# A change to a kernel

A Trainium2 kernel in raw Bass. Each change is traced through the code before it is run; then its result is given, and at the end why.

## The inputs

From the reference program:

~~~python
kernel_name = 'mk_conv_preact_d2_conv_nhwc512_r2_5e03ec'
_drawn_inputs = setup_inputs
def setup_inputs(seed: int=0):
    np.random.seed(seed)
    _w = jnp.asarray
    def _rec_inputs():
        import jax
        import jax.numpy as jnp
        _gk = jax.random.key(seed)
        x = -0.0003929 + 0.9999 * jax.random.normal(jax.random.fold_in(_gk, 1), (8, 32, 32, 256), jnp.float32)
        return x
    x = _rec_inputs()
    def _L0_conv_setup():
        import jax, jax.numpy as jnp
        import numpy as np
        DIM = 256
        NUM_HEADS = 8
        B, NW, W = (8, 32, 32)
        key = jax.random.key(seed)
        k1, k2, k3 = jax.random.split(key, 3)
        x = jax.random.normal(k1, (B, NW, W, DIM), dtype=jnp.float32)
        w_qkv = jax.random.normal(k2, (DIM, 3 * DIM), dtype=jnp.float32) * DIM ** (-0.5)
        w_proj = jax.random.normal(k3, (DIM, DIM), dtype=jnp.float32) * DIM ** (-0.5)
        b_proj = jnp.zeros((DIM,), dtype=jnp.float32)
        return {'x': x, 'w_qkv': w_qkv, 'w_proj': w_proj, 'b_proj': b_proj}
    _L0_conv_all = _L0_conv_setup()
    _L0_conv_in = {k: v for k, v in _L0_conv_all.items() if k in ('w_qkv', 'w_proj', 'b_proj')}
    del _L0_conv_all
    def _L1_conv_setup():
        import jax, jax.numpy as jnp
        import numpy as np
        key = jax.random.key(seed)
        k1, k2, k3, k4, k5 = jax.random.split(key, 5)
        B, H, W, C = (4, 32, 32, 256)
        ratio = 8
        d = C // ratio
        x = jax.random.normal(k1, (B, H, W, C), dtype=jnp.float32)
        Wq = jax.random.normal(k2, (C, d), dtype=jnp.float32) * np.sqrt(2.0 / C)
        Wk = jax.random.normal(k3, (C, d), dtype=jnp.float32) * np.sqrt(2.0 / C)
        Wv = jax.random.normal(k4, (C, C), dtype=jnp.float32) * np.sqrt(2.0 / C)
        gamma = jax.random.normal(k5, (1,), dtype=jnp.float32)
        return {'x': x, 'Wq': Wq, 'Wk': Wk, 'Wv': Wv, 'gamma': gamma}
    _L1_conv_all = _L1_conv_setup()
    _L1_conv_in = {k: v for k, v in _L1_conv_all.items() if k in ('Wq', 'Wk', 'Wv', 'gamma')}
    del _L1_conv_all
    return {'x': x, 'L0_conv_w_qkv': _L0_conv_in['w_qkv'], 'L0_conv_w_proj': _L0_conv_in['w_proj'], 'L0_conv_b_proj': _L0_conv_in['b_proj'], 'L1_conv_Wq': _L1_conv_in['Wq'], 'L1_conv_Wk': _L1_conv_in['Wk'], 'L1_conv_Wv': _L1_conv_in['Wv'], 'L1_conv_gamma': _L1_conv_in['gamma']}
def setup_inputs(seed=0):
    import zlib
    import numpy as np
    out = dict(_drawn_inputs(seed))
    spreads = {'L0_conv_b_proj': (0.0, 0.1)}
    factors = {}
    for name, (base, spread) in spreads.items():
        noise = np.random.default_rng([zlib.crc32(name.encode()), seed]).standard_normal(out[name].shape)
        drawn = base * np.exp(spread * noise) if base else spread * noise
        out[name] = jnp.asarray(drawn.astype(out[name].dtype))
    for name, factor in factors.items():
        out[name] = (out[name] * factor).astype(out[name].dtype)
    return out
~~~

## The kernel

This version passes the check below. Parts that the changes do not touch are left out, as marked.

~~~python
import concourse.bass as bass
from concourse import mybir
from contextlib import ExitStack
F32 = mybir.dt.float32
F16 = mybir.dt.float16
ALU = mybir.AluOpType
ACT = mybir.ActivationFunctionType
X = mybir.AxisListType.X
P = 128
IMAGES, TOKENS, CH = 8, 1024, 256
TILES = TOKENS // P
CT = CH // P
CHUNK = 512
CHUNKS = TOKENS // CHUNK
TPC = CHUNK // P
HEADS, DH = 8, 32
WIN = 32
GROUP = 8
VCOL = CH + 2
EPS = 1e-5
ROW_SCALE = 2.0 ** 15
def nth(b, per, n):
    return b * per + n
def build(nc, x, w_qkv, w_proj, b_proj, wq1, wk1, wv1, gamma, ident_d, group_d, masks_d, out):
    x_v = x.rearrange("b (t y) w c -> b t (y w) c", t=TILES)
    out_v = out.rearrange("b (t y) w c -> b t (y w) c", t=TILES)
    with ExitStack() as ctx:
        def sb(name, shape, dt=F32):
            return ctx.enter_context(nc.sbuf_tensor(name, shape, dt))
        def sem(name):
            return ctx.enter_context(nc.semaphore(name))
# ... lines 32 to 36 left out
        wqkv_h, wqkv_l = sb("wqkv_h", [P, CT, 3 * CH], F16), sb("wqkv_l", [P, CT, 3 * CH], F16)
        wp_h, wp_l = sb("wp_h", [P, CT, CH], F16), sb("wp_l", [P, CT, CH], F16)
        wqk1_h, wqk1_l = sb("wqk1_h", [P, CT, P], F16), sb("wqk1_l", [P, CT, P], F16)
        wv1_h, wv1_l = sb("wv1_h", [P, CT, CH], F16), sb("wv1_l", [P, CT, CH], F16)
# ... lines 41 to 44 left out
        unit = sb("unit", [P, 5])
        unit_inv = sb("unit_inv", [P, 5])
# ... lines 47 to 56 left out
        a_nh, a_nl = sb("a_nh", [P, CT, TOKENS], F16), sb("a_nl", [P, CT, TOKENS], F16)
        qkT = sb("qkT", [P, 4, TOKENS])
        v_tok = sb("v_tok", [P, TILES, CH])
# ... lines 60 to 84 left out
        wqkv_f = stage[:, 0:1536].rearrange("p (a n) -> p a n", a=CT)
        wp_f = stage[:, 1536:2048].rearrange("p (a n) -> p a n", a=CT)
        wqk1_f = stage[:, 2048:2304].rearrange("p (a n) -> p a n", a=CT)
        wv1_f = stage[:, 2304:2816].rearrange("p (a n) -> p a n", a=CT)
        weights = [(wqkv_f, wqkv_h, wqkv_l), (wp_f, wp_h, wp_l), (wqk1_f, wqk1_h, wqk1_l), (wv1_f, wv1_h, wv1_l)]
        pa = ctx.enter_context(nc.psum_tensor("pa", [P, 4, CHUNK], F32))
        pb = ctx.enter_context(nc.psum_tensor("pb", [P, 4, CHUNK], F32))
        s_const, s_w, s_chain = sem("s_const"), sem("s_w"), sem("s_chain")
        s_wmax, s_wmaxT, s_diag, s_unit_ps, s_ready = sem("s_wmax"), sem("s_wmaxT"), sem("s_diag"), sem("s_unit_ps"), sem("s_ready")
        s_pool = sem("s_pool")
        a_load = [sem(f"a_load{c}") for c in range(CHUNKS)]
        a_xb = sem("a_xb")
        a_x1 = sem("a_x1")
# ... lines 98 to 101 left out
        a_v = sem("a_v")
        a_qe = sem("a_qe")
        a_ke = sem("a_ke")
        a_ve = sem("a_ve")
        a_max = sem("a_max")
        a_sub = sem("a_sub")
# ... lines 108 to 118 left out
        b_qkl = sem("b_qkl")
# ... lines 120 to 131 left out
        b_eh = sem("b_eh")
# ... lines 133 to 158 left out
        def after(eng, s, value):
            if not (isinstance(value, int) and value <= 0):
                eng.wait_ge(s, value)
        def all_steps(eng, first, second):
            def peeled(half, i):
                half(i, *(0 <= n < IMAGES for n in (i, i - 1, i + 1, i + 2)))
            peeled(second, -2)
            for i in range(-1, 2):
                peeled(first, i)
                peeled(second, i)
            with eng.Fori(2, IMAGES - 3) as i:
                first(i, True, True, True, True)
                second(i, True, True, True, True)
            for i in range(IMAGES - 3, IMAGES + 1):
                peeled(first, i)
                peeled(second, i)
# ... lines 175 to 190 left out
        def _(sp):
            sp.dma_start(ident[:], ident_d).then_inc(s_const, 16)
            def load(b):
                for c in range(CHUNKS):
                    after(sp, n_["a"]["tr"], nth(b, 4, 0))
                    sp.nop(nofuse=True)
                    after(sp, a_xb, nth(b, 1, 0))
                    sp.nop(nofuse=True)
                    src = x_v[b] if isinstance(b, int) else x_v[bass.ds(b, 1)].rearrange("o t p c -> (o t) p c")
                    sp.dma_start(xin[:, c * TPC:(c + 1) * TPC, :],
                                 src[c * TPC:(c + 1) * TPC].rearrange("t p c -> p t c")).then_inc(a_load[c], 16)
            def b_stacks(b):
                sp.wait_ge(b_qkl, nth(b, 2, 2))
                sp.nop(nofuse=True)
                after(sp, b_st, nth(b, 8, 0))
                sp.nop(nofuse=True)
                sp.dma_start(q_stack[0:64, :], qk_hl[0:64, :]).then_inc(b_stack, 16)
                sp.dma_start(k_stack[32:96, :], qk_hl[64:128, :]).then_inc(b_stack, 16)
                sp.dma_start(q_stack[64:96, :], qk_hl[0:32, :]).then_inc(b_stack, 16)
                sp.dma_start(k_stack[0:32, :], qk_hl[64:96, :]).then_inc(b_stack, 16)
            def a_regroup(b):
                sp.wait_ge(a_ol, nth(b, 1, 1))
                sp.nop(nofuse=True)
                after(sp, a_y, nth(b, 4, 0))
                sp.nop(nofuse=True)
                for r in range(4):
                    for s in range(4):
                        sp.dma_start(o_dst[32 * s:32 * s + 32, r], o_src[32 * r:32 * r + 32, s]).then_inc(a_ox, 16)
            def first(i, b, o, m, f):
                for j in range(3):
                    if o: store_pair(sp, i - 1, j)
            def second(i, b, o, m, f):
                if m: a_regroup(i + 1)
                if f and not (isinstance(i, int) and i + 3 >= IMAGES): load(i + 3)
                if m: b_stacks(i + 1)
            load(0)
            sp.dma_start(wp_f, w_proj.rearrange("(a p) n -> p a n", p=P)).then_inc(s_w, 16)
            for n, w in enumerate((wq1, wq1, wk1, wk1)):
                sp.dma_start(wqk1_f[:, :, n * 32:(n + 1) * 32], w.rearrange("(a p) n -> p a n", p=P)).then_inc(s_w, 16)
            all_steps(sp, first, second)
            for j in range(4):
                sp.wait_ge(b_out[j], nth(IMAGES, 16, 0))
        @block.tensor
        def _(pe):
            def transposes(k, b, jobs):
                u = bufs[k]
                for j in jobs:
                    c, ct = divmod(j, CT)
                    if k == "a":
                        bank = j
                        pe.wait_ge(a_load[c], nth(b, 16, 16))
                        after(pe, a_sub, nth(b, 2, 0))
                    else:
                        bank = 2 + j % 2
                        pe.wait_ge(a_x1, nth(b, 4, 2 * (c + 1)))
                        if j < 2:
                            after(pe, b_vl, nth(b, 4, j - 1))
                        else:
                            pe.wait_ge(u["s_xt"], nth(b, 4, j - 1))
                    for t in range(TPC):
                        last = nc.tensor.transpose(u["ps"][:, bank, t * P:(t + 1) * P],
                                                   u["src"][:, c * TPC + t, ct * P:(ct + 1) * P], ident[:])
                    last.then_inc(u["s_tr"], 1)
            def group_mean(k, b):
                u = bufs[k]
                pe.wait_ge(u["s_mv"], nth(b, 2, 2))
                if k == "a":
                    after(pe, b_qkl, nth(b, 2, -2))
                nc.tensor.matmul(pb[:, 2, u["col"]:u["col"] + CT], group_avg[:], u["mv"][:, :, 0], start=True, stop=True).then_inc(u["s_gm"], 1)
            def group_var(k, b):
                u = bufs[k]
                pe.wait_ge(u["s_var"], nth(b, 1, 1))
                nc.tensor.matmul(pb[:, 3, u["col"]:u["col"] + CT], group_avg[:], u["e"][:], start=True, stop=True).then_inc(u["s_gv"], 1)
# ... lines 264 to 269 left out
            def project(out_ap, lhs, wh, wl, cols):
                for ct in range(CT):
                    last = split3(out_ap, (lhs[0][:, ct], lhs[1][:, ct]), (wh[:, ct, cols], wl[:, ct, cols]),
                                  start=(ct == 0), stop=(ct == CT - 1))
                return last
            def a_project_qk(b, c, ds):
                for d in ds:
# ... lines 277 to 281 left out
                    elif d < 2:
                        pe.wait_ge(a_qe, nth(b, 4, d + 1))
                    else:
                        pe.wait_ge(a_ke, nth(b, 4, d - 1))
                    project_T(pa[:, d, :], wqkv_h, wqkv_l, slice(d * P, (d + 1) * P), c, a_nh, a_nl).then_inc(a_qk, 1)
            def a_project_v(b, js):
                for j in js:
                    if j < 2:
                        pe.wait_ge(a_qe, nth(b, 4, 3 + j))
                    else:
                        pe.wait_ge(a_ke, nth(b, 4, 1 + j))
                    for t in range(2):
                        tok = slice((2 * j + t) * P, (2 * j + t + 1) * P)
                        last = project(pa[:, j, t * CH:(t + 1) * CH], (a_nh[:, :, tok], a_nl[:, :, tok]),
                                       wqkv_h, wqkv_l, slice(2 * CH, 3 * CH))
                    last.then_inc(a_v, 1)
            def a_scores(b, c, ts):
                if ts[0] == 0:
                    if c:
                        pe.wait_ge(a_sub, nth(b, 2, c))
                    else:
                        pe.wait_ge(a_qe, nth(b, 4, 4))
                        pe.wait_ge(a_ke, nth(b, 4, 4))
                        pe.wait_ge(a_ve, nth(b, 4, 4))
                    pe.nop(nofuse=True)
                for t in ts:
                    for g in range(2):
                        for w in range(4):
                            n = (c * TPC + t) * 4 + w
                            tok = slice(n * WIN, (n + 1) * WIN)
                            for r in range(4):
                                rows = slice(32 * r, 32 * r + 32)
                                col = (2 * t + g) * WIN
                                last = nc.tensor.matmul(pa[32 * w:32 * w + 32, r, col:col + WIN],
                                                        qkT[rows, g, tok], qkT[rows, 2 + g, tok], start=True, stop=True)
                if ts[-1] == TPC - 1:
                    last.then_inc(a_s, 1)
            def a_output(b, b_next, ts):
                if ts[0] == 0:
                    pe.wait_ge(a_pt, nth(b, 2, 2))
                    pe.nop(nofuse=True)
                    if b_next:
                        pe.wait_ge(n_["a"]["xt"], nth(b, 4, 8))
                        pe.nop(nofuse=True)
                for t in ts:
                    for g in range(2):
                        for r in range(4):
                            h = 4 * g + r
                            blk = (r * 8 + 2 * (t % TPC) + g) * WIN
                            for w in range(4):
                                rows = slice(32 * w, 32 * w + 32)
                                col = (2 * t + g) * WIN
                                last = nc.tensor.matmul(pa[32 * r:32 * r + 32, w, col:col + WIN], v_tok[rows, t, h * DH:(h + 1) * DH],
                                                        pT[rows, t // TPC, blk:blk + WIN], start=True, stop=True)
                if ts[-1] == TILES - 1:
                    last.then_inc(a_o, 1)
            def a_projection(b, b_next, js):
                for j in js:
# ... lines 340 to 349 left out
                    last.then_inc(a_y, 1)
            def b_project_qk(b, c):
                pe.wait_ge(n_["b"]["nl"], nth(b, 4, 2 * c + 2))
                project_T(pb[:, 2 + c, :], wqk1_h, wqk1_l, slice(0, P), c, b_nh, b_nl).then_inc(b_qk, 1)
            def b_project_v(b, f, js):
                for j in js:
# ... lines 356 to 362 left out
                        tok = slice((2 * j + t) * P, (2 * j + t + 1) * P)
                        last = project(pb[:, 2 + j % 2, t * CH:(t + 1) * CH], (b_nh[:, :, tok], b_nl[:, :, tok]), wv1_h, wv1_l, slice(0, CH))
                    last.then_inc(b_v, 1)
            def b_energy(b, it):
                pe.wait_ge(b_stack, nth(b, 64, 64))
                if it == 0:
                    after(pe, b_eh, nth(b, 8, 0))
                else:
                    pe.wait_ge(b_max, nth(b, 8, it))
                for c in range(CHUNKS):
                    last = nc.tensor.matmul(pb[:, c, :], k_stack[0:96, it * P:(it + 1) * P],
                                            q_stack[0:96, c * CHUNK:(c + 1) * CHUNK], start=True, stop=True)
                last.then_inc(b_s, 1)
# ... lines 376 to 381 left out
            def b_energy_T(b, jt):
                if jt == 0:
                    pe.wait_ge(b_rowl, nth(b, 1, 1))
                else:
                    pe.wait_ge(b_eh, nth(b, 8, jt))
                for c in range(CHUNKS):
                    last = nc.tensor.matmul(pb[:, c, :], q_stack[0:98, jt * P:(jt + 1) * P],
                                            k_stack[0:98, c * CHUNK:(c + 1) * CHUNK], start=True, stop=True)
                last.then_inc(b_st, 1)
            def b_output(b, it, b_next, jts=range(TILES)):
                if jts[0] == 0:
                    pe.wait_ge(b_el, nth(b, 8, 8))
                    if it >= 2:
                        pe.wait_ge(b_y, nth(b, 8, it - 1))
                    elif b_next:
                        pe.wait_ge(b_qkl, nth(b, 2, 4))
                    else:
                        pe.wait_ge(b_vl, nth(b, 4, 4))
                rows = slice(it * P, (it + 1) * P)
                for jt in jts:
                    last = split3(pb[:, 2 + it % 2, 0:CH + 1], (e_h[:, jt, rows], e_l[:, jt, rows]),
                                  (v_h[:, jt, 0:CH + 1], v_l[:, jt, 0:CH + 1]), start=(jt == 0), stop=(jt == TILES - 1))
                if jts[-1] == TILES - 1:
                    last.then_inc(b_pv, 1)
            def first(i, b, o, m, f):
                for it in range(3):
                    if o: b_output(i - 1, it, b)
                    if b: b_energy(i, it)
                    if f and it == 0: transposes("a", i + 2, range(4))
                for it in range(3, 7):
                    if o: b_output(i - 1, it, b, range(0, 4))
                    if m: a_output(i + 1, f, (2 * it - 6,))
                    if o: b_output(i - 1, it, b, range(4, 8))
                    if b: b_energy(i, it)
                    if m: a_output(i + 1, f, (2 * it - 5,))
                    if f and it == 4: group_mean("a", i + 2)
                    if f and it == 5: group_var("a", i + 2)
                if b: b_energy(i, 7)
                if o: b_output(i - 1, 7, b)
            def second(i, b, o, m, f):
                if b: b_max_rows(i)
                if b: b_project_v(i, f, (0, 1))
                if b: b_energy_T(i, 0)
                if f: a_project_qk(i + 2, 0, (0, 1))
                if b: b_energy_T(i, 1)
                if b: b_project_v(i, f, (2, 3))
                if b: b_energy_T(i, 2)
                if f: a_project_qk(i + 2, 0, (2, 3))
                if b: b_energy_T(i, 3)
                if m: a_projection(i + 1, f, (0, 1))
                if b: b_energy_T(i, 4)
                if m: a_projection(i + 1, f, (2, 3))
                if m: transposes("b", i + 1, (0, 1))
                if b: b_energy_T(i, 5)
                if f: a_project_qk(i + 2, 1, (0, 1))
                if m: transposes("b", i + 1, (2, 3))
                if b: b_energy_T(i, 6)
                if f: a_project_qk(i + 2, 1, (2, 3))
                if b: b_energy_T(i, 7)
                if f: a_project_v(i + 2, (0, 1, 2))
                if m: group_mean("b", i + 1)
                if f: a_project_v(i + 2, (3,))
                if f: a_scores(i + 2, 0, (0, 1))
                if m: group_var("b", i + 1)
                if f: a_scores(i + 2, 0, (2, 3))
                if m: b_project_qk(i + 1, 0)
                if m: b_project_qk(i + 1, 1)
                if f: a_scores(i + 2, 1, (0, 1))
                if f: a_scores(i + 2, 1, (2, 3))
            pe.wait_ge(s_const, 80)
            first(-2, False, False, False, True)
            pe.wait_ge(s_wmax, 1)
            nc.tensor.transpose(pb[0:5, 0, 0:P], wmax[:], ident[:]).then_inc(s_wmaxT, 1)
            pe.wait_ge(s_diag, 1)
            nc.tensor.matmul(pb[:, 1, 0:5], ones5[:], wmax_diag[:], start=True, stop=True).then_inc(s_unit_ps, 1)
            pe.wait_ge(s_ready, 1)
            all_steps(pe, first, second)
        @block.scalar
        def _(act):
            def copy_T(k, b, jobs):
                u = bufs[k]
                for j in jobs:
                    c, ct = divmod(j, CT)
                    act.wait_ge(u["s_tr"], nth(b, 4, j + 1))
                    nc.scalar.activation(u["xT"][:, ct, c * CHUNK:(c + 1) * CHUNK], u["ps"][:, j if k == "a" else 2 + j % 2, :], ACT.Copy).then_inc(u["s_xt"], 1)
            def normalise(k, b, last):
                u = bufs[k]
                act.wait_ge(u["s_nb"], nth(b, 1, 1))
                for c in range(CHUNKS):
                    for ct in range(CT):
                        j = c * CT + ct
                        if last is not None:
                            act.wait_ge(n_[last[0]]["nl"], nth(last[1], 4, j + 1))
                        if k == "a":
                            src = u["xT"][:, ct, :].rearrange("p (w t k) -> p t w k", w=4, k=WIN)[:, c * TPC:(c + 1) * TPC]
# ... lines 477 to 479 left out
                        nc.scalar.activation(dst, src, ACT.Identity,
                                             scale=u["r"][:, ct:ct + 1], bias=u["nb"][:, ct:ct + 1]).then_inc(u["s_xn"], 1)
            def a_copy_q(b, c):
                for d in range(2):
                    act.wait_ge(a_qk, nth(b, 8, 4 * c + d + 1))
                    after(act, a_s, nth(b, 2, 0))
                    for u in range(2):
                        last = nc.scalar.activation(
                            qkT[:, d, c * CHUNK:(c + 1) * CHUNK].rearrange("p (n s u i) -> p u n s i", s=4, u=2, i=4)[:, u],
                            pa[:, d, :].rearrange("p (n i u s) -> p u n s i", s=4, u=2, i=4)[:, u], ACT.Copy, scale=f_q[:, 0:1])
                    last.then_inc(a_qe, 1)
            def a_copy_v(b, js):
                for j in js:
                    act.wait_ge(a_v, nth(b, 4, j + 1))
                    after(act, a_o, nth(b, 1, 0))
                    nc.scalar.activation(v_tok[:, 2 * j:2 * j + 2, :].rearrange("p t n -> p (t n)"), pa[:, j, :], ACT.Copy).then_inc(a_ve, 1)
            def a_exponential(b, c):
                act.wait_ge(a_sub, nth(b, 2, c + 1))
                nc.scalar.activation(s32[:, c, :], s32[:, c, :], ACT.Exp).then_inc(a_exp, 1)
            def a_out_high(b):
                act.wait_ge(a_o, nth(b, 1, 1))
                after(act, a_ox, nth(b, 256, 0))
                for g in range(2):
                    last = nc.scalar.activation(out_parts(0, g), out_banks(g), ACT.Copy)
                last.then_inc(a_oh, 1)
            def b_qk_high(b):
                for c in range(CHUNKS):
                    act.wait_ge(b_qk, nth(b, 2, c + 1))
                    nc.scalar.activation(qk_h[:, c * CHUNK:(c + 1) * CHUNK], pb[:, 2 + c, :], ACT.Copy).then_inc(b_qkh, 1)
            def b_v_high(b, js):
                for j in js:
                    act.wait_ge(b_v, nth(b, 4, j + 1))
                    after(act, b_pv, nth(b, 8, 0))
                    nc.scalar.activation(v_h[:, 2 * j:2 * j + 2, 0:CH], pb[:, 2 + j % 2, :].rearrange("p (t n) -> p t n", t=2), ACT.Copy).then_inc(b_vh, 1)
# ... lines 514 to 522 left out
            def first(i, b, o, m, f):
                if m: a_exponential(i + 1, 1)
                if f: copy_T("a", i + 2, range(4))
                if f: normalise("a", i + 2, ("b", i) if b else ("a", i + 1) if m else None)
                if m: a_out_high(i + 1)
            def second(i, b, o, m, f):
                if b: b_row_high(i)
                if b: b_v_high(i, (0, 1))
                if b: b_exponential(i, 0)
                if o: store_pair(act, i - 1, 3)
                if f: a_copy_q(i + 2, 0)
                if b: b_exponential(i, 1)
                if b: b_v_high(i, (2, 3))
                for jt in range(2, 5):
                    if b: b_exponential(i, jt)
                if m: copy_T("b", i + 1, (0, 1))
                if b: b_exponential(i, 5)
                if f: a_copy_q(i + 2, 1)
                if m: copy_T("b", i + 1, (2, 3))
                for jt in range(6, 8):
                    if b: b_exponential(i, jt)
                if f: a_copy_v(i + 2, range(4))
                if m: normalise("b", i + 1, ("a", i + 2) if f else ("b", i))
                if f: a_exponential(i + 2, 0)
                if m: b_qk_high(i + 1)
            act.dma_start(group_avg[:], group_d).then_inc(s_const, 16)
            act.dma_start(wqkv_f, w_qkv.rearrange("(a p) n -> p a n", p=P)).then_inc(s_w, 16)
            act.dma_start(wv1_f, wv1.rearrange("(a p) n -> p a n", p=P)).then_inc(s_w, 16)
            act.dma_start(masks[:], masks_d).then_inc(s_const, 16)
            act.dma_start(bias[:], b_proj.rearrange("(o n) -> o n", o=1).broadcast_to([P, CH])).then_inc(s_const, 16)
            act.dma_start(gam[:], gamma.rearrange("(o n) -> o n", o=1).broadcast_to([P, 1])).then_inc(s_const, 16)
            first(-2, False, False, False, True)
            act.wait_ge(s_ready, 1)
            all_steps(act, first, second)
        @block.vector
        def _(dve):
            def stats(k, b):
                u = bufs[k]
                for c in range(CHUNKS):
                    for ct in range(CT):
                        dve.wait_ge(u["s_xt"], nth(b, 4, c * CT + ct + 1))
                        nc.vector.bn_stats(u["st"][:, ct, c, :], u["xT"][:, ct, c * CHUNK:(c + 1) * CHUNK]).then_inc(u["s_bn"], 1)
                dve.wait_ge(u["s_bn"], nth(b, 4, 4))
                dve.nop(nofuse=True)
                for ct in range(CT):
                    nc.vector.bn_aggr(u["mv"][:, ct, :], u["st"][:, ct].rearrange("p c s -> p (c s)")).then_inc(u["s_mv"], 1)
            def group_mean(k, b):
                u = bufs[k]
                dve.wait_ge(u["s_gm"], nth(b, 1, 1))
                nc.vector.tensor_scalar(u["gm"][:], pb[:, 2, u["col"]:u["col"] + CT], -1.0, None, ALU.mult).then_inc(u["s_gmc"], 1)
                dve.wait_ge(u["s_gmc"], nth(b, 1, 1))
                nc.vector.tensor_tensor(u["d"][:], u["mv"][:, :, 0], u["gm"][:], ALU.add).then_inc(u["s_dev"], 1)
                dve.wait_ge(u["s_dev"], nth(b, 1, 1))
                nc.vector.tensor_tensor(u["e"][:], u["d"][:], u["d"][:], ALU.mult).then_inc(u["s_sq"], 1)
                dve.wait_ge(u["s_sq"], nth(b, 1, 1))
                nc.vector.tensor_tensor(u["e"][:], u["e"][:], u["mv"][:, :, 1], ALU.add).then_inc(u["s_var"], 1)
            def group_scale(k, b):
                u = bufs[k]
                dve.wait_ge(u["s_gv"], nth(b, 1, 1))
                nc.vector.tensor_scalar(u["ve"][:], pb[:, 3, u["col"]:u["col"] + CT], EPS, None, ALU.add).then_inc(u["s_ve"], 1)
# ... lines 583 to 590 left out
            def a_copy_k(b, c):
                for d in range(2, 4):
                    dve.wait_ge(a_qk, nth(b, 8, 4 * c + d + 1))
                    after(dve, a_s, nth(b, 2, 0))
                    nc.vector.tensor_copy(qkT[:, d, c * CHUNK:(c + 1) * CHUNK], pa[:, d, :]).then_inc(a_ke, 1)
            heads4 = dict(n=8, k=WIN)
            def a_maximum(b, c):
                dve.wait_ge(a_s, nth(b, 2, c + 1))
                s = pa[:, :, 0:CH].rearrange("p r (n k) -> p r n k", **heads4)
                m = a_rmax[:, c, :].rearrange("p (r n) -> p r n", r=4)
                nc.vector.tensor_reduce(m, s, X, ALU.max).then_inc(a_max, 1)
                dve.wait_ge(a_max, nth(b, 2, c + 1))
                nc.vector.tensor_tensor(s32[:, c, :].rearrange("p (r n k) -> p r n k", r=4, k=WIN), s,
                                        m.unsqueeze(3).broadcast_to([P, 4, 8, WIN]), ALU.subtract).then_inc(a_sub, 1)
            def a_row_sum(b, c):
                dve.wait_ge(a_exp, nth(b, 2, c + 1))
                nc.vector.tensor_reduce(a_rsum[:, c, :], s32[:, c, :].rearrange("p (n k) -> p n k", k=WIN), X, ALU.add).then_inc(a_sum, 1)
                dve.wait_ge(a_sum, nth(b, 2, c + 1))
                nc.vector.reciprocal(a_rinv[:, c, :], a_rsum[:, c, :]).then_inc(a_inv, 1)
            def a_transpose(b, c):
                dve.wait_ge(a_prob, nth(b, 2, c + 1))
                after(dve, a_o, nth(b, 1, 0))
                nc.vector.transpose(pT[:, c, :], s32[:, c, :]).then_inc(a_pt, 1)
            def a_out_low(b):
                dve.wait_ge(a_oh, nth(b, 1, 1))
                for g in range(2):
                    last = nc.vector.tensor_tensor(out_parts(1, g), out_banks(g), out_parts(0, g), ALU.subtract)
                last.then_inc(a_ol, 1)
# ... lines 619 to 633 left out
            def b_v_low(b, js):
                for j in js:
                    dve.wait_ge(b_vh, nth(b, 4, j + 1))
                    nc.vector.tensor_tensor(v_l[:, 2 * j:2 * j + 2, 0:CH], pb[:, 2 + j % 2, :].rearrange("p (t n) -> p t n", t=2),
                                            v_h[:, 2 * j:2 * j + 2, 0:CH], ALU.subtract).then_inc(b_vl, 1)
            def b_maximum(b, it):
                dve.wait_ge(b_s, nth(b, 8, it + 1))
                nc.vector.tensor_reduce(max_neg[:, it:it + 1], pb[:, 0:2, :].rearrange("p a n -> p (a n)"),
                                        X, ALU.max, negate=True).then_inc(b_max, 1)
            def b_duplicate(b):
                dve.wait_ge(b_max, nth(b, 8, 8))
                nc.vector.tensor_scalar(max_dup[:], max_neg[:].unsqueeze(2).broadcast_to([P, TILES, 2]),
                                        1.0 / ROW_SCALE, None, ALU.mult).then_inc(b_dup, 1)
            def b_row_low(b):
                dve.wait_ge(b_rowh, nth(b, 1, 1))
                nc.vector.scalar_tensor_tensor(k_stack[96:98, :], max_row[96:98, :], masks[96:98, 1:2],
                                               pb[96:98, 0:2, :].rearrange("p a n -> p (a n)"), ALU.mult, ALU.add).then_inc(b_rowl, 1)
            def b_exp_low(b, jt):
                dve.wait_ge(b_eh, nth(b, 8, jt + 1))
                nc.vector.tensor_tensor(e_l[:, jt, :], e32[:, jt % 2, :], e_h[:, jt, :], ALU.subtract).then_inc(b_el, 1)
            def b_result(b, it):
                dve.wait_ge(b_copy, nth(b, 4, it // 2 + 1))
                dve.wait_ge(b_pv, nth(b, 8, it + 1))
                nc.vector.reciprocal(y_inv[:, it:it + 1], pb[:, 2 + it % 2, CH:CH + 1]).then_inc(b_yinv, 1)
                dve.wait_ge(b_yinv, nth(b, 8, it + 1))
                nc.vector.tensor_tensor(y_fac[:, it:it + 1], y_inv[:, it:it + 1], f_out[:, 0:1], ALU.mult).then_inc(b_yfac, 1)
                dve.wait_ge(b_yfac, nth(b, 8, it + 1))
                nc.vector.scalar_tensor_tensor(y[:, it, :], pb[:, 2 + it % 2, 0:CH], y_fac[:, it:it + 1], y[:, it, :],
                                               ALU.mult, ALU.add).then_inc(b_y, 1)
            def first(i, b, o, m, f):
                if m: a_maximum(i + 1, 1)
                if m: a_row_sum(i + 1, 0)
                if b: b_maximum(i, 0)
                if o: b_result(i - 1, 0)
                if m: a_row_sum(i + 1, 1)
                if b: b_maximum(i, 1)
                if m: a_transpose(i + 1, 0)
                if o: b_result(i - 1, 1)
                if b: b_maximum(i, 2)
                if m: a_transpose(i + 1, 1)
                if f: stats("a", i + 2)
                if o: b_result(i - 1, 2)
                if b: b_maximum(i, 3)
                if o: b_result(i - 1, 3)
                if b: b_maximum(i, 4)
                if f: group_mean("a", i + 2)
                if o: b_result(i - 1, 4)
                if b: b_maximum(i, 5)
                if f: group_scale("a", i + 2)
                if o: b_result(i - 1, 5)
                if b: b_maximum(i, 6)
                if f: norm_high("a", i + 2)
                if o: b_result(i - 1, 6)
                if b: b_maximum(i, 7)
                if b: b_duplicate(i)
                if m: a_out_low(i + 1)
                if o: b_result(i - 1, 7)
            def second(i, b, o, m, f):
                if b: b_row_low(i)
                if b: b_v_low(i, (0, 1))
                if b: b_exp_low(i, 0)
                if b: b_v_low(i, (2, 3))
                if b: b_exp_low(i, 1)
                if f: a_copy_k(i + 2, 0)
                if b: b_exp_low(i, 2)
                if m: a_residual(i + 1, (0, 1))
                if b: b_exp_low(i, 3)
                if m: a_residual(i + 1, (2, 3))
                if b: b_exp_low(i, 4)
                if b: b_exp_low(i, 5)
                if f: a_copy_k(i + 2, 1)
                if m: stats("b", i + 1)
                if b: b_exp_low(i, 6)
                if b: b_exp_low(i, 7)
                if m: group_mean("b", i + 1)
                if m: group_scale("b", i + 1)
                if m: norm_high("b", i + 1)
                if f: a_maximum(i + 2, 0)
                if m: b_qk_low(i + 1)
            chain = [0]
            def link(ins):
                chain[0] += 1
                ins.then_inc(s_chain, 1)
                dve.wait_ge(s_chain, chain[0])
            first(-2, False, False, False, True)
            dve.wait_ge(s_const, 80)
            dve.wait_ge(s_w, 112)
            for n, w in enumerate((wqkv_f, wp_f, wqk1_f[:, :, 0:32], wqk1_f[:, :, 64:96], wv1_f)):
# ... lines 722 to 726 left out
            link(nc.vector.memset(ones5[:], 1.0))
            nc.vector.tensor_scalar(wmax_diag[:], ident[0:5, 0:5], wmax_all[:, 0:1], None, ALU.mult).then_inc(s_diag, 1)
            dve.wait_ge(s_unit_ps, 1)
            link(nc.vector.tensor_copy(unit[:], pb[:, 1, 0:5]))
            link(nc.vector.reciprocal(unit_inv[:], unit[:]))
            link(nc.vector.scalar_tensor_tensor(f_q[:], unit[:, 0:1], DH ** -0.5, unit[:, 0:1], ALU.mult, ALU.mult))
            link(nc.vector.tensor_tensor(f_proj[:], unit[:, 0:1], unit[:, 1:2], ALU.mult))
            link(nc.vector.tensor_tensor(f_energy[:], unit[:, 2:3], unit[:, 3:4], ALU.mult))
            link(nc.vector.tensor_tensor(f_out[:], unit[:, 4:5], gam[:], ALU.mult))
            for w, n in ((wqkv_f, 0), (wp_f, 1), (wqk1_f[:, :, 0:64], 2), (wqk1_f[:, :, 64:128], 3), (wv1_f, 4)):
                link(nc.vector.tensor_scalar(w, w, unit_inv[:, n:n + 1], None, ALU.mult))
            for f, h, l in weights:
                link(nc.vector.tensor_copy(h[:], f))
            for f, h, l in weights:
                last = nc.vector.tensor_tensor(l[:], f, h[:], ALU.subtract)
            dve.wait_ge(s_pool, 5)
            last.then_inc(s_ready, 1)
            all_steps(dve, first, second)
        @block.gpsimd
        def _(pool):
            def rstd(k, b):
                u = bufs[k]
                pool.wait_ge(u["s_ve"], nth(b, 1, 1))
                nc.gpsimd.tensor_tensor(u["r"][:], u["ve"][:], minus_half[:], ALU.pow).then_inc(u["s_r"], 1)
                pool.wait_ge(u["s_r"], nth(b, 1, 1))
                nc.gpsimd.tensor_tensor(u["nb"][:], u["gm"][:], u["r"][:], ALU.mult).then_inc(u["s_nb"], 1)
            def norm_low(k, b):
                u = bufs[k]
                for c in range(CHUNKS):
                    for ct in range(CT):
                        j = c * CT + ct
                        cols = slice(c * CHUNK, (c + 1) * CHUNK)
                        pool.wait_ge(u["s_nh"], nth(b, 4, j + 1))
                        nc.gpsimd.tensor_tensor(u["nl"][:, ct, cols], u["xn"][:, j, :], u["nh"][:, ct, cols], ALU.subtract).then_inc(u["s_nl"], 1)
            def add_bias(b):
                for c in range(CHUNKS):
                    pool.wait_ge(a_load[c], nth(b, 16, 16))
                after(pool, a_x1, nth(b, 4, 0))
                nc.gpsimd.tensor_tensor(xb[:], xin[:], bias[:].unsqueeze(1).broadcast_to([P, TILES, CH]), ALU.add).then_inc(a_xb, 1)
            def a_probabilities(b, c):
                pool.wait_ge(a_inv, nth(b, 2, c + 1))
                v = s32[:, c, :].rearrange("p (n k) -> p n k", k=WIN)
                nc.gpsimd.tensor_tensor(v, v, a_rinv[:, c, :].unsqueeze(2).broadcast_to([P, 32, WIN]), ALU.mult).then_inc(a_prob, 1)
            def b_keep(b, j):
                pool.wait_ge(a_x1, nth(b, 4, j + 1))
                after(pool, b_out[j], nth(b, 16, 0))
                pool.nop(nofuse=True)
                nc.gpsimd.tensor_copy(y[:, 2 * j:2 * j + 2, :], x1[:, 2 * j:2 * j + 2, :]).then_inc(b_copy, 1)
            def first(i, b, o, m, f):
                if m: a_probabilities(i + 1, 0)
                if m: a_probabilities(i + 1, 1)
                if b: b_keep(i, 0)
                if f: rstd("a", i + 2)
                if f: norm_low("a", i + 2)
                for j in (1, 2):
                    if b: b_keep(i, j)
            def second(i, b, o, m, f):
                if b: b_keep(i, 3)
                if f: add_bias(i + 2)
                if m: rstd("b", i + 1)
                if m: norm_low("b", i + 1)
            nc.gpsimd.memset(q_stack[96:128, :], ROW_SCALE).then_inc(s_pool, 1)
            pool.wait_ge(s_pool, 1)
            nc.gpsimd.memset(k_stack[96:128, :], 0.0).then_inc(s_pool, 1)
            pool.wait_ge(s_pool, 2)
            nc.gpsimd.memset(v_h[:, :, CH:VCOL], 1.0).then_inc(s_pool, 1)
            nc.gpsimd.memset(v_l[:, :, CH:VCOL], 0.0).then_inc(s_pool, 1)
            nc.gpsimd.memset(minus_half[:], -0.5).then_inc(s_pool, 1)
            pool.wait_ge(s_pool, 5)
            pool.wait_ge(s_const, 80)
            first(-2, False, False, False, True)
            all_steps(pool, first, second)
_INS = ["x", "L0_conv_w_qkv", "L0_conv_w_proj", "L0_conv_b_proj", "L1_conv_Wq", "L1_conv_Wk", "L1_conv_Wv", "L1_conv_gamma"]
def kernel(**inputs):
# ... lines 801 to 813 left out
    args = [nc.dram_tensor(name, a.shape, _mybir.dt.from_np(a.dtype), kind="ExternalInput").ap() for name, a in arrays.items()]
    out = nc.dram_tensor("out_0", (IMAGES, 32, 32, CH), _mybir.dt.float32, kind="ExternalOutput").ap()
# ... lines 816 to 819 left out
~~~

## The check

Each version is built for the chip and then run in the instruction-level simulator with its race detector on. The run must end, and the outputs must be finite and agree with the reference within bounds. A version can fail by a data race, a semaphore race, a deadlock, NaN or inf, wrong values, a read of memory that it has not written, or a refusal by the build. The simulator fills memory that was never written with NaN and refuses most reads of bytes that still belong to an earlier tile.

## Change 1, to the kernel above

~~~diff
--- before.py
+++ after.py
@@ -86,11 +86,14 @@
         wp_f = stage[:, 1536:2048].rearrange("p (a n) -> p a n", a=CT)
         wqk1_f = stage[:, 2048:2304].rearrange("p (a n) -> p a n", a=CT)
         wv1_f = stage[:, 2304:2816].rearrange("p (a n) -> p a n", a=CT)
-        weights = [(wqkv_f, wqkv_h, wqkv_l), (wp_f, wp_h, wp_l), (wqk1_f, wqk1_h, wqk1_l), (wv1_f, wv1_h, wv1_l)]
+        scaled = [(wqkv_f, wqkv_h[:], wqkv_l[:], 0), (wp_f, wp_h[:], wp_l[:], 1),
+                  (wqk1_f[:, :, 0:64], wqk1_h[:, :, 0:64], wqk1_l[:, :, 0:64], 2),
+                  (wqk1_f[:, :, 64:128], wqk1_h[:, :, 64:128], wqk1_l[:, :, 64:128], 3), (wv1_f, wv1_h[:], wv1_l[:], 4)]
         pa = ctx.enter_context(nc.psum_tensor("pa", [P, 4, CHUNK], F32))
         pb = ctx.enter_context(nc.psum_tensor("pb", [P, 4, CHUNK], F32))
         s_const, s_w, s_chain = sem("s_const"), sem("s_w"), sem("s_chain")
         s_wmax, s_wmaxT, s_diag, s_unit_ps, s_ready = sem("s_wmax"), sem("s_wmaxT"), sem("s_diag"), sem("s_unit_ps"), sem("s_ready")
+        s_unit, s_high = sem("s_unit"), sem("s_high")
         s_pool = sem("s_pool")
         a_load = [sem(f"a_load{c}") for c in range(CHUNKS)]
         a_xb = sem("a_xb")
@@ -223,10 +226,10 @@
                 if m: a_regroup(i + 1)
                 if f and not (isinstance(i, int) and i + 3 >= IMAGES): load(i + 3)
                 if m: b_stacks(i + 1)
-            load(0)
             sp.dma_start(wp_f, w_proj.rearrange("(a p) n -> p a n", p=P)).then_inc(s_w, 16)
             for n, w in enumerate((wq1, wq1, wk1, wk1)):
                 sp.dma_start(wqk1_f[:, :, n * 32:(n + 1) * 32], w.rearrange("(a p) n -> p a n", p=P)).then_inc(s_w, 16)
+            load(0)
             all_steps(sp, first, second)
             for j in range(4):
                 sp.wait_ge(b_out[j], nth(IMAGES, 16, 0))
@@ -286,35 +289,36 @@
                     project_T(pa[:, d, :], wqkv_h, wqkv_l, slice(d * P, (d + 1) * P), c, a_nh, a_nl).then_inc(a_qk, 1)
             def a_project_v(b, js):
                 for j in js:
-                    if j < 2:
-                        pe.wait_ge(a_qe, nth(b, 4, 3 + j))
+                    if j == 0:
+                        pe.wait_ge(a_qe, nth(b, 4, 4))
+                    elif j == 1:
+                        pe.wait_ge(a_ke, nth(b, 4, 4))
                     else:
-                        pe.wait_ge(a_ke, nth(b, 4, 1 + j))
-                    for t in range(2):
-                        tok = slice((2 * j + t) * P, (2 * j + t + 1) * P)
-                        last = project(pa[:, j, t * CH:(t + 1) * CH], (a_nh[:, :, tok], a_nl[:, :, tok]),
+                        pe.wait_ge(a_ve, nth(b, 4, j - 1))
+                    for t in range(2 * j, 2 * j + 2):
+                        tok = slice(t * P, (t + 1) * P)
+                        last = project(pa[:, t % 4, CH:2 * CH], (a_nh[:, :, tok], a_nl[:, :, tok]),
                                        wqkv_h, wqkv_l, slice(2 * CH, 3 * CH))
                     last.then_inc(a_v, 1)
-            def a_scores(b, c, ts):
+            def a_scores(b, ts):
                 if ts[0] == 0:
-                    if c:
-                        pe.wait_ge(a_sub, nth(b, 2, c))
-                    else:
-                        pe.wait_ge(a_qe, nth(b, 4, 4))
-                        pe.wait_ge(a_ke, nth(b, 4, 4))
-                        pe.wait_ge(a_ve, nth(b, 4, 4))
+                    pe.wait_ge(a_qe, nth(b, 4, 4))
+                    pe.wait_ge(a_ke, nth(b, 4, 4))
+                    pe.nop(nofuse=True)
+                if ts[0] == TPC:
+                    pe.wait_ge(a_ve, nth(b, 4, 4))
                     pe.nop(nofuse=True)
                 for t in ts:
                     for g in range(2):
                         for w in range(4):
-                            n = (c * TPC + t) * 4 + w
+                            n = t * 4 + w
                             tok = slice(n * WIN, (n + 1) * WIN)
                             for r in range(4):
                                 rows = slice(32 * r, 32 * r + 32)
                                 col = (2 * t + g) * WIN
                                 last = nc.tensor.matmul(pa[32 * w:32 * w + 32, r, col:col + WIN],
                                                         qkT[rows, g, tok], qkT[rows, 2 + g, tok], start=True, stop=True)
-                if ts[-1] == TPC - 1:
+                if ts[-1] % TPC == TPC - 1:
                     last.then_inc(a_s, 1)
             def a_output(b, b_next, ts):
                 if ts[0] == 0:
@@ -404,20 +408,22 @@
                 if jts[-1] == TILES - 1:
                     last.then_inc(b_pv, 1)
             def first(i, b, o, m, f):
-                for it in range(3):
-                    if o: b_output(i - 1, it, b)
+                for it in range(4):
+                    if o: b_output(i - 1, it, b, range(0, 4))
+                    if m and it == 0: a_scores(i + 1, (6,))
+                    if o: b_output(i - 1, it, b, range(4, 8))
+                    if m and it == 0: a_scores(i + 1, (7,))
                     if b: b_energy(i, it)
-                    if f and it == 0: transposes("a", i + 2, range(4))
-                for it in range(3, 7):
+                    if f and it == 1: transposes("a", i + 2, range(4))
+                for it in range(4, 8):
+                    if b and it == 7: b_energy(i, it)
                     if o: b_output(i - 1, it, b, range(0, 4))
-                    if m: a_output(i + 1, f, (2 * it - 6,))
+                    if m: a_output(i + 1, f, (2 * it - 8,))
                     if o: b_output(i - 1, it, b, range(4, 8))
-                    if b: b_energy(i, it)
-                    if m: a_output(i + 1, f, (2 * it - 5,))
+                    if m: a_output(i + 1, f, (2 * it - 7,))
+                    if b and it < 7: b_energy(i, it)
                     if f and it == 4: group_mean("a", i + 2)
                     if f and it == 5: group_var("a", i + 2)
-                if b: b_energy(i, 7)
-                if o: b_output(i - 1, 7, b)
             def second(i, b, o, m, f):
                 if b: b_max_rows(i)
                 if b: b_project_v(i, f, (0, 1))
@@ -438,23 +444,21 @@
                 if b: b_energy_T(i, 6)
                 if f: a_project_qk(i + 2, 1, (2, 3))
                 if b: b_energy_T(i, 7)
-                if f: a_project_v(i + 2, (0, 1, 2))
-                if m: group_mean("b", i + 1)
-                if f: a_project_v(i + 2, (3,))
-                if f: a_scores(i + 2, 0, (0, 1))
-                if m: group_var("b", i + 1)
-                if f: a_scores(i + 2, 0, (2, 3))
-                if m: b_project_qk(i + 1, 0)
-                if m: b_project_qk(i + 1, 1)
-                if f: a_scores(i + 2, 1, (0, 1))
-                if f: a_scores(i + 2, 1, (2, 3))
+                for j in range(4):
+                    if f: a_project_v(i + 2, (j,))
+                    if m and j == 0: group_mean("b", i + 1)
+                    if m and j == 1: group_var("b", i + 1)
+                    if f: a_scores(i + 2, (j,))
+                for c in range(CHUNKS):
+                    if m: b_project_qk(i + 1, c)
+                    if f: a_scores(i + 2, (TPC + c,))
             pe.wait_ge(s_const, 80)
-            first(-2, False, False, False, True)
             pe.wait_ge(s_wmax, 1)
             nc.tensor.transpose(pb[0:5, 0, 0:P], wmax[:], ident[:]).then_inc(s_wmaxT, 1)
             pe.wait_ge(s_diag, 1)
             nc.tensor.matmul(pb[:, 1, 0:5], ones5[:], wmax_diag[:], start=True, stop=True).then_inc(s_unit_ps, 1)
-            pe.wait_ge(s_ready, 1)
+            first(-2, False, False, False, True)
+            pe.wait_ge(s_ready, 2)
             all_steps(pe, first, second)
         @block.scalar
         def _(act):
@@ -492,7 +496,8 @@
                 for j in js:
                     act.wait_ge(a_v, nth(b, 4, j + 1))
                     after(act, a_o, nth(b, 1, 0))
-                    nc.scalar.activation(v_tok[:, 2 * j:2 * j + 2, :].rearrange("p t n -> p (t n)"), pa[:, j, :], ACT.Copy).then_inc(a_ve, 1)
+                    v_in = pa[:, 2 * j % 4:2 * j % 4 + 2, CH:2 * CH]
+                    nc.scalar.activation(v_tok[:, 2 * j:2 * j + 2, :], v_in, ACT.Copy).then_inc(a_ve, 1)
             def a_exponential(b, c):
                 act.wait_ge(a_sub, nth(b, 2, c + 1))
                 nc.scalar.activation(s32[:, c, :], s32[:, c, :], ACT.Exp).then_inc(a_exp, 1)
@@ -541,8 +546,9 @@
                 if m: copy_T("b", i + 1, (2, 3))
                 for jt in range(6, 8):
                     if b: b_exponential(i, jt)
-                if f: a_copy_v(i + 2, range(4))
+                if f: a_copy_v(i + 2, (0, 1))
                 if m: normalise("b", i + 1, ("a", i + 2) if f else ("b", i))
+                if f: a_copy_v(i + 2, (2, 3))
                 if f: a_exponential(i + 2, 0)
                 if m: b_qk_high(i + 1)
             act.dma_start(group_avg[:], group_d).then_inc(s_const, 16)
@@ -551,8 +557,10 @@
             act.dma_start(masks[:], masks_d).then_inc(s_const, 16)
             act.dma_start(bias[:], b_proj.rearrange("(o n) -> o n", o=1).broadcast_to([P, CH])).then_inc(s_const, 16)
             act.dma_start(gam[:], gamma.rearrange("(o n) -> o n", o=1).broadcast_to([P, 1])).then_inc(s_const, 16)
+            act.wait_ge(s_unit, 1)
+            for w, h, l, u in scaled:
+                nc.scalar.activation(h, w, ACT.Copy, scale=unit_inv[:, u:u + 1]).then_inc(s_high, 1)
             first(-2, False, False, False, True)
-            act.wait_ge(s_ready, 1)
             all_steps(act, first, second)
         @block.vector
         def _(dve):
@@ -596,7 +604,7 @@
             heads4 = dict(n=8, k=WIN)
             def a_maximum(b, c):
                 dve.wait_ge(a_s, nth(b, 2, c + 1))
-                s = pa[:, :, 0:CH].rearrange("p r (n k) -> p r n k", **heads4)
+                s = pa[:, :, c * CH:(c + 1) * CH].rearrange("p r (n k) -> p r n k", **heads4)
                 m = a_rmax[:, c, :].rearrange("p (r n) -> p r n", r=4)
                 nc.vector.tensor_reduce(m, s, X, ALU.max).then_inc(a_max, 1)
                 dve.wait_ge(a_max, nth(b, 2, c + 1))
@@ -686,11 +694,12 @@
                 if o: b_result(i - 1, 6)
                 if b: b_maximum(i, 7)
                 if b: b_duplicate(i)
-                if m: a_out_low(i + 1)
                 if o: b_result(i - 1, 7)
             def second(i, b, o, m, f):
                 if b: b_row_low(i)
-                if b: b_v_low(i, (0, 1))
+                if b: b_v_low(i, (0,))
+                if m: a_out_low(i + 1)
+                if b: b_v_low(i, (1,))
                 if b: b_exp_low(i, 0)
                 if b: b_v_low(i, (2, 3))
                 if b: b_exp_low(i, 1)
@@ -704,8 +713,8 @@
                 if f: a_copy_k(i + 2, 1)
                 if m: stats("b", i + 1)
                 if b: b_exp_low(i, 6)
+                if m: group_mean("b", i + 1)
                 if b: b_exp_low(i, 7)
-                if m: group_mean("b", i + 1)
                 if m: group_scale("b", i + 1)
                 if m: norm_high("b", i + 1)
                 if f: a_maximum(i + 2, 0)
@@ -715,7 +724,6 @@
                 chain[0] += 1
                 ins.then_inc(s_chain, 1)
                 dve.wait_ge(s_chain, chain[0])
-            first(-2, False, False, False, True)
             dve.wait_ge(s_const, 80)
             dve.wait_ge(s_w, 112)
             for n, w in enumerate((wqkv_f, wp_f, wqk1_f[:, :, 0:32], wqk1_f[:, :, 64:96], wv1_f)):
@@ -728,17 +736,17 @@
             nc.vector.tensor_scalar(wmax_diag[:], ident[0:5, 0:5], wmax_all[:, 0:1], None, ALU.mult).then_inc(s_diag, 1)
             dve.wait_ge(s_unit_ps, 1)
             link(nc.vector.tensor_copy(unit[:], pb[:, 1, 0:5]))
-            link(nc.vector.reciprocal(unit_inv[:], unit[:]))
+            nc.vector.reciprocal(unit_inv[:], unit[:]).then_inc(s_unit, 1)
             link(nc.vector.scalar_tensor_tensor(f_q[:], unit[:, 0:1], DH ** -0.5, unit[:, 0:1], ALU.mult, ALU.mult))
             link(nc.vector.tensor_tensor(f_proj[:], unit[:, 0:1], unit[:, 1:2], ALU.mult))
             link(nc.vector.tensor_tensor(f_energy[:], unit[:, 2:3], unit[:, 3:4], ALU.mult))
             link(nc.vector.tensor_tensor(f_out[:], unit[:, 4:5], gam[:], ALU.mult))
-            for w, n in ((wqkv_f, 0), (wp_f, 1), (wqk1_f[:, :, 0:64], 2), (wqk1_f[:, :, 64:128], 3), (wv1_f, 4)):
-                link(nc.vector.tensor_scalar(w, w, unit_inv[:, n:n + 1], None, ALU.mult))
-            for f, h, l in weights:
-                link(nc.vector.tensor_copy(h[:], f))
-            for f, h, l in weights:
-                last = nc.vector.tensor_tensor(l[:], f, h[:], ALU.subtract)
+            for n, (w, h, l, u) in enumerate(scaled):
+                dve.wait_ge(s_high, n + 1)
+                last = nc.vector.scalar_tensor_tensor(l, w, unit_inv[:, u:u + 1], h, ALU.mult, ALU.subtract)
+                if n == 0:
+                    last.then_inc(s_ready, 1)
+            first(-2, False, False, False, True)
             dve.wait_ge(s_pool, 5)
             last.then_inc(s_ready, 1)
             all_steps(dve, first, second)
~~~

### Trace

1. The diff, in order.
 - `weights` becomes `scaled`: five slices of `stage`, f16 high and low parts, and unit columns 0 to 4.
 - New semaphores `s_unit` and `s_high`.
 - SP issues `load(0)` after the weight DMAs.
 - `a_project_v`: output moves to `pa[:, t % 4, CH:2 * CH]`; waits on `a_qe`, `a_ke`, `a_ve`.
 - `a_scores`: tiles 0 to 7 fill columns 0:512 of all four `pa` banks; the `a_sub` wait goes, and the `a_ve` wait moves to tile 4.
 - PE `first`: scores 6 and 7 enter, transposes move to `it == 1`, `a_output` spans `it` 4 to 7.
 - PE `second`: V projection, group statistics and scores interleave.
 - PE startup: `first(-2)` follows the unit matmul, and `s_ready` is awaited at 2.
 - ACT: `a_copy_v` reads two half banks and is split around `normalise`; it makes the high weight parts; its `s_ready` wait goes.
 - DVE: `a_maximum` reads columns `c * CH` onwards; `a_out_low` moves to `second`; `group_mean("b")` moves up; setup is rewritten, with `first(-2)` after it.

2. Does the new setup have producers for every read? DVE waits `s_const` 80 and `s_w` 112. The counts are 5 x 16 = 80, and wp 16 + wq/wk 64 + two ACT loads 32 = 112. `reciprocal(unit_inv)` increments `s_unit`, and ACT waits for 1 before reading `stage` and `unit_inv`, so ACT inherits the DMA order. The n-th `activation` raises `s_high` to n+1, which DVE awaits before `scalar_tensor_tensor`. The DVE read of `unit_inv` is thus ordered through ACT. Columns 0:64 take unit 2 and 64:128 take unit 3, as before. The operands are SBUF only, with [P,1] scales; legal.

3. Is `s_ready` sound? Both increments come from DVE, at n = 0 and n = 4, and PE waits for 2. ScalarE and VectorE queues are FIFO, so the second follows all five low parts. `last.then_inc` is written after `wait_ge(s_pool, 5)` but attaches to the earlier instruction, as in the old arrangement; DVE itself still passes `s_pool` 5 before `all_steps`, and its later increments carry that order. ACT lost its `s_ready` wait: its first use of `f_q` is in `a_copy_q`, behind `a_qk`, produced by PE after `s_ready` 2. That covers it.

4. Can startup stall? PE finishes the unit matmul before `first(-2)`. DVE needs `s_high`, which needs only `s_unit`. Then transposes, `copy_T`, `stats`, `group_mean`, `group_var`, `group_scale`, `rstd` and `normalise` follow in compatible orders. The Pool memsets wait for none of these. No cycle appears.

5. Is the V projection byte-correct? j=0 writes t=0,1 into banks 0,1 columns 256:512 after `a_qe` 4; j=1 writes banks 2,3 after `a_ke` 4; j=2 reuses banks 0,1 after `a_ve` 1; j=3 reuses banks 2,3 after `a_ve` 2. `2 * j % 4` is 0,2,0,2, matching the reader. Each accumulation ends before the next matmul with `start=True`, so cleared bits hurt no open group.

6. Do the scores reach the right bytes? t=0..3 give columns 0:256, t=4..7 give 256:512. `a_s` increments at t=3 and t=7. `a_maximum` with c=0 and c=1 reads those halves. Tile 4 waits for `a_ve` 4, so V has left columns 256:512. The values agree.

7. Do the moved blocks form a cycle? In `second`, PE passes `group_mean("b")` and `group_var("b")` at j=0,1, before `a_ve` is first needed at j=2. ACT copies V 0,1, then `normalise("b")`, then V 2,3; the normalise inputs need only those two PE steps. Scores 6,7 come before the first `b_energy` of `first`, while DVE starts with `a_maximum(i + 1, 1)`; `b_output(i - 1, 0)` ahead of them needs only work of the previous half. Transposes at `it == 1` wait for `a_sub` of both chunks. `a_output` covers 2it-8 and 2it-7: 0,1 to 6,7. `a_out_low` needs `a_oh`, and `b_v_low(0)` before it needs V work at the start of PE `second`. The waits in `b_project_v`, `a_project_qk` and `a_projection` are left out and not guessed. No printed line makes a cycle.

8. Are the four `pa` banks still used by one engine at a time? Take image 0, `second(-2)`. `a_project_v(0, (0,))` raises `a_v` to 1. ACT `a_copy_v` j=0 waits `a_v` 1, then reads `pa[:, 0:2, 256:512]` on all 128 partitions. Meanwhile PE runs `a_scores(0, (0,))`, whose waits are `a_qe` 4 and `a_ke` 4, both possibly met already. It writes `pa[32w:32w+32, r, 0:64]` for r=0..3, banks 0 and 1 included. Nothing makes those matmuls await `a_ve` 1. The bytes are disjoint, but the bank and quadrants are the same. As the Trainium skill's PSUM page states, two different engines on one bank x quadrant collide even on disjoint columns, with wrong reads and no arbitration.

9. Does another wait close it? The old `a_scores` waited for `a_ve` 4 before tile 0; that wait now stands only at tile 4. For j=1, `a_project_v` waits for `a_ke` only, so score tile 1 is free too. The first `a_ve` wait is at j=2, after score tiles 0 and 1. The gap stays open.

10. Is there a second pair? After t=3, `a_s` is 1 and DVE `a_maximum(b, 0)` reads columns 0:256 of banks 0 to 3, then the subtraction reads them again. PE tiles 4,5 of the same half need only `a_ve` 4 and write columns 256:320 and 320:384 of those banks. The removed `a_sub` wait had separated exactly this. Tiles 6,7 in `first` have no `a_sub` wait either. The pair recurs for every image.

11. Are the printed `pb` uses exclusive by contrast? `b_output` it and it+2 share a bank and are separated by `b_y`; DVE takes `group_mean("a")` before `b_result(i - 1, 4)`, both in bank 2. Those stay separated, so the overlap is confined to `pa`.

12. Weighing: setup, values, bytes and wait order close on the printed lines. What remains is unordered access to one PSUM bank by PE with ACT, met first at image 0, then by PE with DVE. The expected first failure is a PSUM bank conflict. The doubt is whether disjoint columns in a bank are counted by the detector.

Verdict before the run: it fails with a data race (chance of passing: 30 in 100).

### Result

The version failed with a data race.

~~~text
PsumBankConflict: PSUM bank conflict (core 0): Activation READ(pa) and the earlier PE WRITE(pa) both use PSUM bank 0, partitions 0-31, and nothing orders them: the earlier instruction is PE instruction #97 and engine Activation is only synchronized with PE instructions through #80.
Prior Instruction I-515 :  PE Matmult out=[dt.float32@pa_set+32:[[2048, 32], [1, 32]]] in=[dt.float32@qkT_set+3072:[[4096, 32], [1, 32]], dt.float32@qkT_set+1024:[[4096, 32], [1, 32]]] start_tensor_calc=True stop_tensor_calc=True tile_size=(32, 32) tile_position=(0, 0) 
Current Instruction I-7067 : ACT Activation wait:S[a_v]>=1 out=[dt.float32@v_tok_set:[[2048, 128], [1, 512]]] in=[dt.float32@pa_set+256:[[2048, 128], [512, 2], [1, 256]], 0, 1, 0] func=ActivationFunctionType.Copy  update:S[a_ve]++1
~~~

## Trying a fix

Steps 8 and 9 found this. PE #97 writes `pa` column 32, so it is tile 0's g=1, w=0, r=0 matmul; ACT's `pa+256` read after `a_v` 1 is synchronized only through #80. Tiles 0 to 3 need `a_ve` t+1; step 10's pair needs `a_sub` 1 at tile 4.

~~~diff
--- before.py
+++ after.py
@@ -306,6 +306,9 @@
                     pe.wait_ge(a_ke, nth(b, 4, 4))
                     pe.nop(nofuse=True)
+                if ts[0] < TPC:
+                    pe.wait_ge(a_ve, nth(b, 4, ts[0] + 1))
+                    pe.nop(nofuse=True)
                 if ts[0] == TPC:
-                    pe.wait_ge(a_ve, nth(b, 4, 4))
+                    pe.wait_ge(a_sub, nth(b, 2, 1))
                     pe.nop(nofuse=True)
                 for t in ts:
~~~

Each V copy ends before the next score tile, and both reads of `a_maximum` chunk 0 end before tile 4. The new risk is a cycle. Tile 2 now waits for `a_ve` 3 behind `normalise("b")`, but PE has passed both group matmuls by then; `a_sub` 1 needs only tiles 0 to 3 and that normalisation. PSUM and SBUF totals stay the same. Left-out waits around the moved `a_out_low` keep some doubt, yet a pass is likely. Chance of passing: 83 in 100.

The patched version passed the check.

The run confirms that the two sets of waits together clear the check; neither was tested alone, and the patched version was not run on a chip. The patch cures the fault, giving up the overlap of each V copy with its score tile and of `a_maximum` chunk 0 with tile 4. "`a_sub` 1 needs only tiles 0 to 3 and that normalisation" is false: DVE's queue also puts `b_exp_low(i, 7)` ahead of `a_maximum`.

## Why change 1 failed

The rule is bank exclusivity: two engines must not touch one PSUM bank and quadrant at once, whatever the columns. Before the change, `a_scores` waited for `a_ve` 4 ahead of chunk 0 and for `a_sub` ahead of chunk 1.

A chip would be harmed if the two overlapped in time: the Trainium skill's PSUM page says colliding reads mostly return wrong data. Not run on a chip.

The trace in hindsight. The forecast was right. Steps 8 and 9 decided it and hold.

Step 10's "Tiles 6,7 in `first` have no `a_sub` wait either" holds literally. Once `o` and `b` are true, however, `b_output` waits for `b_qkl`, which DVE raises after `a_maximum(i + 1, 0)`, so those tiles are then ordered. Tiles 4 and 5 were open.

That second pair is real on the printed lines but is not in the message. The patched version closes it with the `a_sub` wait at tile 4, which also covers tiles 6 and 7 by PE's order.

Step 12 counts only PE with ACT and PE with DVE, and so misses a third pair. In the changed version `a_s` 1 did not need `a_ve` 4, so DVE's `a_maximum` chunk 0 could read the four `pa` banks while ACT's V copies 2 and 3 read them. The patch closes that pair as well, because tile 3 now waits for `a_ve` 4 before `a_s` rises.

The result settles step 12's doubt: disjoint columns in one bank are counted. Step 7 left waits in unprinted lines open; the patched version's pass shows no deadlock there.

To carry over. When a change packs two products into different columns of one PSUM bank and drops or delays the wait between them, check each engine's accesses, reads and writes alike, against every other engine's accesses by bank and quadrant, not by bytes.
